# A change to a kernel

A Trainium2 kernel in raw Bass. Each change is traced through the code before it is run; then its result is given, and at the end why.

## The inputs

From the reference program:

~~~python
kernel_name = 'mk_gnn_resnorm_d4_gnn_r8_17ee26'
~~~

The reference program's inputs, by name, type and shape:

~~~text
x: float32 [6250, 64]
src: int32 [200000]
dst: int32 [200000]
edge_attr_32: float32 [200000, 32]
edge_attr_4: float32 [200000, 4]
edge_type_33: int32 [200000]
edge_type_64: int32 [200000]
L0_gnn_w1: float32 [32, 32]
L0_gnn_b1: float32 [32]
L0_gnn_w2: float32 [32, 1024]
L0_gnn_b2: float32 [1024]
L1_gnn_weight: float32 [8, 64, 64]
L1_gnn_w_comp: float32 [64, 8]
L1_gnn_loop_weight: float32 [64, 64]
L1_gnn_bias: float32 [64]
L2_gnn_weight: float32 [64, 64]
L2_gnn_bias: float32 [64]
L3_gnn_relation_emb: float32 [32, 64]
~~~

## The kernel

This version passes the check below. Parts that the changes do not touch are left out, as marked.

~~~python
from contextlib import ExitStack
import concourse.bass as bass
from concourse import mybir
ALU = mybir.AluOpType
ACT = mybir.ActivationFunctionType
F32 = mybir.dt.float32
I32 = mybir.dt.int32
U32 = mybir.dt.uint32
BF16 = mybir.dt.bfloat16
AX = mybir.AxisListType.X
P = 128
N, D, E = 6250, 64, 200000
NC = (N + P - 1) // P
NPAD = NC * P
LAST = N - (NC - 1) * P
EP = 125
ET = E // EP
GS = 2 * P
BG = 8
BT = 2 * BG
NG = -(-(E + NC * (GS - 1)) // GS)
NB = -(-NG // BG)
NB += NB % 2
NG = NB * BG
NT = NG * 2
SLOTS = NG * GS
MUL, HID, SH, NBAS, NREL1 = 16, 32, 4, 8, 64
NREL3 = 32
RA = 48
R_SH, R_SRC, R_LANE, R_COEF = 32, 36, 37, 40
RB = 4
# ... lines 32 to 39 left out
class Chain:
    def __init__(self, eng, sem):
        self.eng, self.sem, self.n = eng, sem, 0
    def step(self, ins):
        self.n += 1
        ins.then_inc(self.sem, 1)
    def sync(self):
        self.eng.wait_ge(self.sem, self.n)
    def do(self, ins):
        self.step(ins)
        self.sync()
    def restart(self):
        self.eng.sem_clear(self.sem)
        self.n = 0
def hold(eng, turn, sem, val):
    eng.wait_ge(sem, val)
    eng.sem_inc(turn, 1)
def alloc(nc, ctx):
    def sb(name, shape, dt=F32):
        return ctx.enter_context(nc.sbuf_tensor(name, shape, dt))
    def ps(name, shape, dt=F32):
        return ctx.enter_context(nc.psum_tensor(name, shape, dt))
    def sem(name):
        return ctx.enter_context(nc.semaphore(name))
    return sb, ps, sem
def rank_phase(nc, g, x, src, dst, rec_a, rec_b):
    with ExitStack() as ctx:
        sb, ps, sem = alloc(nc, ctx)
# ... lines 68 to 73 left out
        acc = sb("acc", [EP, ET])
# ... lines 75 to 89 left out
        loaded = sem("loaded")
        x_zeroed = sem("x_zeroed")
        filled = sem("filled")
        chain_s = sem("rank_chain")
# ... lines 94 to 99 left out
        block = ctx.enter_context(nc.Block())
        @block.gpsimd
        def _(pool):
            imprecise = dict(allow_small_or_imprecise_dtypes=True)
            pool.iota(g["row"][:, :], [[1, P]], base=0, channel_multiplier=0, **imprecise).then_inc(iota_done, 1)
            pool.iota(g["lane"][:, :], [[1, 1]], base=0, channel_multiplier=1, **imprecise).then_inc(iota_done, 1)
            pool.iota(gidx[:, :], [[1, NG]], base=0, channel_multiplier=0, **imprecise).then_inc(iota_done, 1)
            f = fill[:, :].rearrange("p (n r) -> p n r", r=RA)
            pool.memset(f[:, :, 0:R_LANE], 0.0).then_inc(fill_done, 1)
            pool.memset(f[:, :, R_LANE:R_LANE + 1], -1.0).then_inc(fill_done, 1)
            pool.memset(f[:, :, R_LANE + 1:RA], 0.0).then_inc(fill_done, 1)
            f = fill_b[:, :].rearrange("p (n r) -> p n r", r=RB)
            pool.memset(f[:, :, 0:1], -1.0).then_inc(fill_done, 1)
            pool.memset(f[:, :, 1:RB], 0.0).then_inc(fill_done, 1)
        @block.sync
        def _(sp):
            for k, a in enumerate((dst, src)):
                sp.dma_start(raw[k][:, :], a).then_inc(loaded, 16)
            sp.wait_ge(x_zeroed, 1)
            full = (NC - 1) * P
            sp.dma_start(g["x"][:, 0:NC - 1, :], x[0:full, :].rearrange("(c p) d -> p c d", p=P)).then_inc(loaded, 16)
            sp.dma_start(g["x"][0:LAST, NC - 1, :], x[full:N, :]).then_inc(loaded, 16)
            sp.wait_ge(fill_done, 5)
            per = SLOTS // P // 13
            ra = rec_a.rearrange("(p m n) r -> p m (n r)", p=P, n=13)
            rb = rec_b.rearrange("(p m n) r -> p m (n r)", p=P, n=13 * 8)
            m_a, m_b = per, per // 8
            with sp.Fori(0, m_a) as m:
                sp.dma_start(ra[:, bass.ds(m, 1), :], fill[:, :]).then_inc(filled, 16)
            with sp.Fori(0, m_b) as m:
                sp.dma_start(rb[:, bass.ds(m, 1), :], fill_b[:, :]).then_inc(filled, 16)
            sp.wait_ge(filled, 16 * (m_a + m_b))
            sp.wait_ge(loaded, 64)
        @block.tensor
        def _(pe):
            for k in range(2):
                pe.wait_ge(counted, k + 1)
                pe.matmul(p_small[0:NC, 0:1], count[:, :], g["ones"][0:EP, 0:1], start=True, stop=True).then_inc(totals, 1)
# ... lines 138 to 140 left out
                pe.matmul(p_offs[0:EP, 0:NC], g["tri"][0:EP, 0:EP], count[:, :], start=False, stop=True).then_inc(placed, 1)
# ... lines 142 to 146 left out
        def _(dve):
# ... lines 148 to 155 left out
            dve.wait_ge(loaded, 64)
            for k in range(2):
                ch.step(dve.tensor_scalar(high_i[:, :], raw[k][:, :], 7, None, ALU.arith_shift_right))
                ch.step(dve.tensor_copy(g["node"][k][:, :], raw[k][:, :]))
# ... lines 160 to 163 left out
                ch.do(dve.scalar_tensor_tensor(out=g["low"][k][:, :], in0=high[:, :], scalar=-float(P), in1=g["node"][k][:, :],
                                               op0=ALU.mult, op1=ALU.add))
# ... lines 166 to 168 left out
                    ch.do(dve.tensor_scalar(mask[:, :], high[:, :], g["row"][0:EP, bass.ds(c, 1)], 0.0, ALU.is_equal, ALU.add,
                                            accum_out=count[:, bass.ds(c, 1)]))
# ... lines 171 to 190 left out
                for f in range(PACK - 2, 0, -1):
                    ch.do(dve.scalar_tensor_tensor(out=four[:, :, f], in0=four[:, :, f + 1], scalar=float(2 ** CBITS),
                                                   in1=four[:, :, f], op0=ALU.mult, op1=ALU.add))
                ch.do(dve.scalar_tensor_tensor(out=g["map"][k][:, :], in0=four[:, :, 1], scalar=float(2 ** CBITS),
                                               in1=four[:, :, 0], op0=ALU.mult, op1=ALU.add))
                ch.restart()
                with dve.Fori(0, NC) as c:
                    ch.do(dve.tensor_scalar(mask[:, :], high[:, :], g["row"][0:EP, bass.ds(c, 1)], None, ALU.is_equal))
                    ch.do(dve.tensor_tensor_scan(run[:, :], ones[:, :], mask[:, :], offs[:, bass.ds(c, 1)], ALU.mult, ALU.add))
# ... lines 200 to 230 stand in the diff
        ready = sem("s_ready")
        chain_s = sem("s_chain")
        typed = sem("typed")
        hots = sem("hots")
        edges_done = sem("edges_done")
        deg_done = sem("deg_done")
        acted = sem("acted")
        turn = sem("s_turn")
# ... lines 239 to 255 stand in the diff
            for q in range(2):
                pool.dma_start(scrap[:, q, :], b1).then_inc(sent[q], 16)
            with pool.Fori(0, NBLK // 2) as it:
                for q in range(2):
                    b = it * 2 + q
                    hold(pool, turn, typed, b + 1)
# ... lines 262 to 277 stand in the diff
            pe.sem_inc(deg_done, 1)
            with pe.Fori(0, NBLK // 2) as it:
                for q in range(2):
                    b = it * 2 + q
                    hold(pe, turn, typed, b + 1)
# ... lines 283 to 292 stand in the diff
                        for j in range(C):
                            ins = pe.matmul(p_deg[k][:, 0:NC], ohl[:, k, j, :], ohh[:, k, j, :], start=False,
                                            stop=False, skip_group_check=True)
                    ins.then_inc(deg_done, 1)
        @block.scalar
        def _(act):
            act.sem_inc(acted, 2 * SEED)
# ... lines 300 to 341 stand in the diff
                    for k in range(2):
                        ch.step(dve.tensor_tensor(ohl[:, k, :, :], lane3,
                                                  g["low"][k][:, cols].unsqueeze(2).broadcast_to([EP, C, P]), ALU.is_equal))
                        ch.step(dve.tensor_tensor(ohh[:, k, :, :], chunk3,
                                                  g["high"][k][:, cols].unsqueeze(2).broadcast_to([EP, C, NC]), ALU.is_equal))
                    ch.sync()
                    dve.sem_inc(hots, 1)
                    ch.restart()
            dve.wait_ge(deg_done, NBLK + 1)
# ... lines 351 to 353 left out
def shared(g, names):
    for n in names:
        if n not in g["sems"]:
            g["sems"][n] = g["top"].enter_context(g["nc"].semaphore(n))
# ... lines 358 to 361 left out
        def _(sp):
            for s in sems:
                sp.sem_clear(s)
def bc(ap, shape):
    return ap.broadcast_to(shape)
# ... lines 367 to 371 left out
def norm_phase(nc, g, upd, scale, table, tag, bias=None, relu=False):
    with ExitStack() as ctx:
        sb, ps, sem = alloc(nc, ctx)
        y = sb("y" + tag, [P, NC, D])
        stat = sb("stat" + tag, [P, 4, NC])
        stored = sem("stored" + tag) if table is not None else None
        both = shared(g, ("n_chain", "var_done", "root_done", "x_done"))
        chain_s, var_done, root_done, x_done = both
        ctx.callback(clear_shared, nc, both)
        block = ctx.enter_context(nc.Block())
# ... lines 382 to 404 left out
        def _(act):
            act.wait_ge(var_done, 1)
            act.activation(stat[:, 3, :], stat[:, 2, :], ACT.Sqrt).then_inc(root_done, 1)
        if table is not None:
            @block.sync
            def _(sp):
                sp.wait_ge(x_done, 1)
                store_nodes(sp, table, g["x"], D, stored)
                sp.wait_ge(stored, 32)
def times_phase(nc, g, src, weight, width, dst, tag, w=None):
    with ExitStack() as ctx:
        sb, ps, sem = alloc(nc, ctx)
        K = 7
# ... lines 418 to 422 left out
        loaded = sem("t_loaded" + tag)
        both = shared(g, ("staged", "turn_done", "copied", "out_done", "kept", "t_turn"))
        staged, turn_done, copied, out_done, kept, turn = both
        ctx.callback(clear_shared, nc, both)
        block = ctx.enter_context(nc.Block())
        @block.sync
        def _(sp):
            if weight is not None:
                sp.dma_start(w[:, :], weight).then_inc(loaded, 16)
            else:
                sp.sem_inc(loaded, 16)
            sp.wait_ge(loaded, 16)
        @block.vector
        def _(dve):
            dve.sem_inc(kept, 1)
            with dve.Fori(0, NC // K) as i:
                hold(dve, turn, kept, i + 1)
                dve.tensor_copy(stage[:, :, :], src[:, bass.ds(i * K, K), 0:D]).then_inc(staged, 1)
                hold(dve, turn, out_done, i + 1)
                dve.tensor_copy(dst[:, bass.ds(i * K, K), 0:width],
                                p_out[:, 0:K * width].rearrange("p (k d) -> p k d", d=width)).then_inc(kept, 1)
        @block.tensor
        def _(pe):
            pe.wait_ge(loaded, 16)
            with pe.Fori(0, NC // K) as i:
                hold(pe, turn, staged, i + 1)
                for k in range(K):
                    ins = pe.transpose(p_turn[:, k, :], stage[:, k, :], g["ident"][:, :])
                ins.then_inc(turn_done, 1)
                hold(pe, turn, copied, i + 1)
                for k in range(K):
                    ins = pe.matmul(p_out[:, k * width:(k + 1) * width], turned[:, k, :], w[:, :], start=True, stop=True)
                ins.then_inc(out_done, 1)
        @block.scalar
        def _(act):
            with act.Fori(0, NC // K) as i:
                hold(act, turn, turn_done, i + 1)
                act.activation(turned[:, 0:K, :], p_turn[:, 0:K, :], ACT.Copy).then_inc(copied, 1)
# ... lines 461 to 466 left out
def chunks(eng, gmap, word):
    v = eng.value_load(gmap[0:1, bass.ds(word, 1)], min_val=0, max_val=2 ** (CBITS * PACK) - 1)
    regs = [eng.to_reg((v >> (CBITS * f)) & (2 ** CBITS - 1)) for f in range(PACK)]
    return [eng.bass.s_assert_within(eng.snap(r), 0, NC - 1,
                                     skip_runtime_bounds_check_because="the map's entries are made with a minimum with NC - 1")
            for r in regs]
def add_groups(dve, ch, chunk, acc, part):
# ... lines 474 to 484 stand in the diff
        ident_b = sb("l0_ident_b", [P, P], BF16)
        h_stack = [sb(f"h_stack{q}", [P, BT, 2, 3, KH], BF16) for q in range(2)]
# ... lines 487 to 492 stand in the diff
        vec = sb("vec", [P, BT, 3 * MUL])
        hid_t = [sb(f"hid_t{q}", [3 * KH, 4, 2, P], BF16) for q in range(2)]
        prod = [sb(f"prod{k}", [P, 96, MUL]) for k in range(3)]
        red = sb("red", [P, BT, 96])
        msg = sb("msg", [P, BT, D])
        p_turn = ps("l0_turn", [3 * KH, 4, 2, P], BF16)
        p_rad = [ps(f"p_rad{q}", [P, COLS]) for q in range(2)]
# ... lines 500 to 505 stand in the diff
        block = ctx.enter_context(nc.Block())
        ra = rec_a.rearrange("(n p k) r -> p n (k r)", p=P, k=2)
        @block.sync
        def _(sp):
            sp.dma_start(w2s[0:HID, :], w2).then_inc(loaded, 16)
            sp.dma_start(w2s[HID:HID + 1, :], b2).then_inc(loaded, 16)
            sp.wait_ge(w_split, 1)
# ... lines 513 to 524 stand in the diff
            for q in range(2):
                ch.step(pool.memset(h_stack[q][:, :, 0, :, HID:KH], 1.0))
# ... lines 527 to 570 stand in the diff
            with act.Fori(0, NB) as b:
                for k in range(BT // 4):
                    hold(act, turn, turned, b * (BT // 4) + k + 1)
                    hold(act, turn, rad_done, b * BT + 4 * k + 1)
                    act.activation(hid_t[k % 2][:, :, :, :], p_turn[:, :, :, :], ACT.Copy).then_inc(kept, 1)
        @block.tensor
        def _(pe):
# ... lines 578 to 581 left out
            Q = BT // 4
            def turn_quad(b, q, k):
                hold(pe, turn, kept, b * Q + (k + SEED))
                for j in range(4):
                    for i in range(2):
                        ins = pe.transpose(p_turn[:, j, i, :], h_stack[q][:, 4 * k + j, i, :, :].rearrange("p a c -> p (a c)"),
                                           ident_b[:, :])
                ins.then_inc(turned, 1)
            def tile(b, j):
                hold(pe, turn, tile_done, b * BT + (j + 1))
                for i in range(2):
                    for h in range(2):
                        ins = pe.matmul(p_rad[j % 2][:, h * 512:(h + 1) * 512], hid_t[j // 4 % 2][:, j % 4, i, :],
                                        w_stack[i][:, h * 512:(h + 1) * 512], start=(i == 0), stop=(i == 1))
                ins.then_inc(rad_done, 1)
# ... lines 597 to 603 left out
            def body(b, q, it, left):
# ... lines 605 to 614 left out
                for j in range(BT):
                    ins = pe.matmul(p_sum[:, j // 2, :], hot[q][:, j, :], msg[:, j, :], start=(j % 2 == 0), stop=(j % 2 == 1))
                ins.then_inc(sum_done, 1)
# ... lines 618 to 620 left out
        def _(dve):
# ... lines 622 to 625 left out
            dve.wait_ge(loaded, 32)
# ... lines 627 to 636 left out
            lane3 = bc(g["row"][:, :].unsqueeze(1), [P, BT, P])
            dve.sem_inc(tile_done, SEED)
            dve.sem_inc(rec_used, SEED)
            def hots(q, trip):
                dve.wait_ge(rec_in[q], trip * 16 + 16)
# ... lines 642 to 651 left out
            def reduce(j, behind):
                dve.wait_ge(chain_s, ch.n - behind)
                ch.step(dve.tensor_reduce(red[:, j, :], prod[j % 3][:, :, :], AX, ALU.add))
            EARLY = BG + 2
            def first_tiles(b, q, add=lambda k: None):
                dve.wait_ge(feat_done, b + 1)
                products(b, q, 0)
                products(b, q, 1)
                dve.wait_ge(chain_s, ch.n - 2)
                dve.sem_inc(tile_done, 1)
                reduce(0, 2)
                dve.wait_ge(chain_s, ch.n - 1)
                dve.sem_inc(tile_done, 1)
                for j in range(2, EARLY):
                    products(b, q, j)
                    reduce(j - 1, 2)
                    dve.wait_ge(chain_s, ch.n - 1)
                    dve.sem_inc(tile_done, 1)
                    add(j - 2)
            def body(b, q, it, left):
                for j in range(EARLY, BT):
                    products(b, q, j)
                    reduce(j - 1, 2)
                    dve.wait_ge(chain_s, ch.n - 1)
# ... lines 676 to 679 left out
                sh1 = rec[q][:, :, R_SH + 1:R_SH + SH]
# ... lines 681 to 684 left out
                dve.sem_inc(rec_used, 1)
# ... lines 686 to 710 left out
def relation_phase(nc, g, table, rec_a, z):
    with ExitStack() as ctx:
        sb, ps, sem = alloc(nc, ctx)
        idx = [sb(f"l1_idx{q}", [P, BT], U32) for q in range(2)]
        coef = [sb(f"coef{q}", [P, BT, NBAS]) for q in range(2)]
        hot = [sb(f"l1_hot{q}", [P, BT, P]) for q in range(2)]
        xg = [sb(f"l1_xg{q}", [P, BT, D]) for q in range(2)]
# ... lines 718 to 720 left out
        gathered = [sem(f"l1_gathered{q}") for q in range(2)]
        hot_done, outer_done, sum_done, block_done, turn, chain_s, pc, added = (
            sem("l1_" + n) for n in ("hot_done", "outer_done", "sum_done", "block_done", "turn", "chain", "pool_chain", "added"))
        block = ctx.enter_context(nc.Block())
        ra = rec_a.rearrange("(n p k) r -> p n k r", p=P, k=2)
        @block.sync
        def _(sp):
            with sp.Fori(0, NB // 2) as it:
                for q in range(2):
                    b = it * 2 + q
                    sp.wait_ge(block_done, b + 1)
                    for k in range(2):
                        sp.dma_start(coef[q][:, :, :].rearrange("p (n k) r -> p n k r", k=2)[:, :, k, :],
                                     ra[:, bass.ds(b * BG, BG), k, R_COEF:RA]).then_inc(coef_in[q], 16)
        @block.gpsimd
        def _(pool):
            ch = Chain(pool, pc)
            with pool.Fori(0, NB // 2) as it:
                for q in range(2):
                    b = it * 2 + q
                    hold(pool, turn, block_done, b + 1)
                    ch.do(pool.tensor_copy(idx[q][:, :], g["src_a"][:, bass.ds(b * BT, BT)]))
                    ch.restart()
                    for j in range(BT):
                        pool.indirect_dma_start(xg[q][:, j, :], None, table[:, :],
                                                bass.IndirectOffsetOnAxis(ap=idx[q][:, j:j + 1], axis=0)).then_inc(gathered[q], 16)
        @block.tensor
        def _(pe):
            pe.sem_inc(sum_done, SEED)
            with pe.Fori(0, NB // 2) as it:
                for q in range(2):
                    b = it * 2 + q
                    hold(pe, turn, hot_done, b + 1)
                    for k in range(BG):
                        hold(pe, turn, outer_done, b * BG + (k + 1))
                        hold(pe, turn, added, b * BG + (k + 1))
                        for j in range(2):
                            ins = pe.matmul(p_sum[k % 4][:, :], hot[q][:, 2 * k + j, :],
# ... lines 759 to 769 left out
                ch.do(dve.tensor_tensor(hot[q][:, :, :], lane3, bc(g["lane_a"][:, bass.ds(b * BT, BT)].unsqueeze(2), [P, BT, P]),
                                        ALU.is_equal))
# ... lines 772 to 808 left out
def basis_phase(nc, g, z, wt, acc):
    with ExitStack() as ctx:
        sb, ps, sem = alloc(nc, ctx)
        K = NBAS * D // P
# ... lines 813 to 817 left out
        loaded, staged, turn_done, copied, out_done, kept, turn = (sem("b_" + n) for n in (
            "loaded", "staged", "turn_done", "copied", "out_done", "kept", "turn"))
        block = ctx.enter_context(nc.Block())
        @block.sync
        def _(sp):
            sp.dma_start(w[:, :, :], wt.rearrange("(k p) d -> p k d", p=P)).then_inc(loaded, 16)
            sp.wait_ge(loaded, 16)
        @block.vector
        def _(dve):
            dve.sem_inc(kept, 1)
            with dve.Fori(0, NC) as i:
                hold(dve, turn, kept, i + 1)
                dve.tensor_copy(stage[:, :, :].rearrange("p k d -> p (k d)").unsqueeze(1), z[:, bass.ds(i, 1), :]).then_inc(staged, 1)
                hold(dve, turn, out_done, i + 1)
                at = acc[:, bass.ds(i, 1), :]
                dve.tensor_tensor(at, at, p_out[:, :].unsqueeze(1), ALU.add).then_inc(kept, 1)
        @block.tensor
        def _(pe):
            pe.wait_ge(loaded, 16)
            with pe.Fori(0, NC) as i:
                hold(pe, turn, staged, i + 1)
                for k in range(K):
                    ins = pe.transpose(p_turn[:, k, :], stage[:, k, :], g["ident"][:, :])
                ins.then_inc(turn_done, 1)
                hold(pe, turn, copied, i + 1)
                for k in range(K):
                    ins = pe.matmul(p_out[:, :], turned[:, k, :], w[:, k, :], start=(k == 0), stop=(k == K - 1))
                ins.then_inc(out_done, 1)
        @block.scalar
        def _(act):
            with act.Fori(0, NC) as i:
                hold(act, turn, turn_done, i + 1)
                act.activation(turned[:, :, :], p_turn[:, :, :], ACT.Copy).then_inc(copied, 1)
def bias_phase(nc, g, bias, row, tag):
    with ExitStack() as ctx:
        _, _, sem = alloc(nc, ctx)
        done = sem("bias_in" + tag)
        block = ctx.enter_context(nc.Block())
        @block.sync
        def _(sp):
            sp.dma_start(row[:, :], bias.broadcast_to([P, D])).then_inc(done, 16)
            sp.wait_ge(done, 16)
def spread_phase(nc, g, table, acc):
    with ExitStack() as ctx:
        sb, ps, sem = alloc(nc, ctx)
        idx = [sb(f"l2_idx{q}", [P, BT], U32) for q in range(2)]
        hot = [sb(f"l2_hot{q}", [P, BT, P]) for q in range(2)]
        xg = [sb(f"l2_xg{q}", [P, BT, D]) for q in range(2)]
        p_sum = [ps(f"l2_sum{q}", [P, BG, D]) for q in range(2)]
        gathered = [sem(f"l2_gathered{q}") for q in range(2)]
        hot_done, sum_done, added, turn, chain_s, pc = (
            sem("l2_" + n) for n in ("hot_done", "sum_done", "added", "turn", "chain", "pool_chain"))
        block = ctx.enter_context(nc.Block())
        @block.gpsimd
        def _(pool):
            ch = Chain(pool, pc)
            with pool.Fori(0, NB // 2) as it:
                for q in range(2):
                    b = it * 2 + q
                    hold(pool, turn, sum_done, b + 1)
                    ch.do(pool.tensor_copy(idx[q][:, :], g["src_a"][:, bass.ds(b * BT, BT)]))
                    ch.restart()
                    for j in range(BT):
                        pool.indirect_dma_start(xg[q][:, j, :], None, table[:, :],
                                                bass.IndirectOffsetOnAxis(ap=idx[q][:, j:j + 1], axis=0)).then_inc(gathered[q], 16)
# ... lines 883 to 916 left out
        _, _, sem = alloc(nc, ctx)
        chain_s, rooted, degreed, h_done, stored = (sem("sc_" + n) for n in ("chain", "rooted", "degreed", "h_done", "stored"))
        block = ctx.enter_context(nc.Block())
        @block.vector
        def _(dve):
            ch = Chain(dve, chain_s)
            ch.do(dve.tensor_scalar(g["stat"][:, :], g["deg"][1][:, :], 1.0, None, ALU.add))
            dve.sem_inc(degreed, 1)
            dve.wait_ge(rooted, 1)
            ch.do(dve.reciprocal(g["dis"][:, :], g["stat"][:, :]))
            ch.do(dve.tensor_tensor(h[:, :, :], h[:, :, :], bc(g["dis"][:, :].unsqueeze(2), [P, NC, D]), ALU.mult))
            dve.sem_inc(h_done, 1)
        @block.scalar
        def _(act):
            act.wait_ge(degreed, 1)
            act.activation(g["stat"][:, :], g["stat"][:, :], ACT.Sqrt).then_inc(rooted, 1)
        @block.sync
        def _(sp):
            sp.wait_ge(h_done, 1)
            store_nodes(sp, table, h, D, stored)
            sp.wait_ge(stored, 32)
def in_norm_phase(nc, g):
    with ExitStack() as ctx:
        _, _, sem = alloc(nc, ctx)
        chain_s = sem("in_chain")
        block = ctx.enter_context(nc.Block())
        @block.vector
        def _(dve):
            ch = Chain(dve, chain_s)
            ch.do(dve.tensor_scalar(g["stat"][:, :], g["deg"][0][:, :], 1.0, None, ALU.add))
            ch.do(dve.reciprocal(g["stat"][:, :], g["stat"][:, :]))
def add_phase(nc, acc, h, tag):
    with ExitStack() as ctx:
        _, _, sem = alloc(nc, ctx)
        done = sem("add_done" + tag)
        block = ctx.enter_context(nc.Block())
        @block.vector
        def _(dve):
            dve.tensor_tensor(acc[:, :, :], acc[:, :, :], h[:, :, :], ALU.add).then_inc(done, 1)
            dve.wait_ge(done, 1)
def load_src_order(nc, g, rec_b, rel_emb, rel_tab, rel_t):
    with ExitStack() as ctx:
        sb, ps, sem = alloc(nc, ctx)
        rec = sb("b_rec", [P, NG, 2, RB])
        sq = sb("rel_sq", [NREL3, D])
        p_rel = ps("p_rel", [D, NREL3])
        rec_in, rel_in, chain_s, squared, rooted, turned = (sem("ld_" + n) for n in (
            "rec_in", "rel_in", "chain", "squared", "rooted", "turned"))
        block = ctx.enter_context(nc.Block())
        @block.sync
        def _(sp):
            sp.dma_start(rel_tab[:, 0:D], rel_emb).then_inc(rel_in, 16)
            sp.dma_start(rec[:, :, :, :].rearrange("p n k r -> p n (k r)"),
                         rec_b.rearrange("(n p k) r -> p n (k r)", p=P, k=2)).then_inc(rec_in, 16)
        @block.tensor
        def _(pe):
            pe.wait_ge(rel_in, 16)
            pe.transpose(p_rel[:, :], rel_tab[:, 0:D], g["ident"][0:NREL3, 0:NREL3]).then_inc(turned, 1)
        @block.scalar
        def _(act):
            act.wait_ge(squared, 1)
            act.activation(rel_tab[:, D + 1:D + 2], sq[:, 0:1], ACT.Sqrt).then_inc(rooted, 1)
# ... lines 979 to 997 left out
        sb, ps, sem = alloc(nc, ctx)
        sq = sb("pt_sq" + tag, [P, NC, D])
        t = sb("pt_t" + tag, [P, 6, NC])
        stored = sem("pt_stored" + tag)
        both = shared(g, ("pt_chain", "pt_squared", "pt_rooted", "pt_warped", "pt_done"))
        chain_s, squared, rooted, warped, done = both
        ctx.callback(clear_shared, nc, both)
        block = ctx.enter_context(nc.Block())
# ... lines 1006 to 1031 left out
        def _(act):
            act.wait_ge(squared, 1)
            act.activation(t[:, 2, :], t[:, 1, :], ACT.Sqrt).then_inc(rooted, 1)
            act.wait_ge(rooted, 1)
            act.activation(t[:, 4, :], t[:, 2, :], ACT.Tanh).then_inc(warped, 1)
            act.activation(t[:, 5, :], t[:, 2, :], ACT.Exp, scale=-2.0).then_inc(warped, 1)
        @block.sync
        def _(sp):
            sp.wait_ge(done, 1)
            store_nodes(sp, table, tab, TW, stored)
            sp.wait_ge(stored, 32)
def hop_phase(nc, g, tab, rel_tab, table, acc, tag):
    with ExitStack() as ctx:
        sb, ps, sem = alloc(nc, ctx)
        W, Q = 2 * BT, BT // 2
        NW = NT // W
        idx = [sb(f"h_idx{q}" + tag, [P, W], U32) for q in range(2)]
# ... lines 1049 to 1063 left out
        gathered = [sem(f"h_gathered{q}" + tag) for q in range(2)]
# ... lines 1065 to 1069 left out
        block = ctx.enter_context(nc.Block())
# ... lines 1071 to 1371 left out
def unit_phase(nc, g, acc, ent, tab, tag):
    with ExitStack() as ctx:
        sb, ps, sem = alloc(nc, ctx)
# ... lines 1375 to 1377 left out
        chain_s, squared, rooted = both
        ctx.callback(clear_shared, nc, both)
        block = ctx.enter_context(nc.Block())
# ... lines 1381 to 1395 left out
        def _(act):
            act.wait_ge(squared, 1)
            act.activation(t[:, 1, :], t[:, 0, :], ACT.Sqrt).then_inc(rooted, 1)
def copy_phase(nc, pairs, tag):
    with ExitStack() as ctx:
        _, _, sem = alloc(nc, ctx)
        done = sem("copy_done" + tag)
        block = ctx.enter_context(nc.Block())
        @block.vector
        def _(dve):
            for a, b in pairs:
                dve.tensor_copy(a, b).then_inc(done, 1)
            dve.wait_ge(done, len(pairs))
def run(nc, x, src, dst, ea_t, ea4, type33, type64, w1, b1, w2, b2, wt, w_comp, loop_w, bias1, w_l2, bias2, rel_emb, out):
# ... lines 1410 to 1415 stand in the diff
        sb, _, _ = alloc(nc, top)
        g = {"nc": nc, "top": top, "sems": {}, "x": sb("x_nodes", [P, NC, D]), "row": sb("row", [P, P]), "lane": sb("lane", [P, 1]),
             "ident": sb("ident", [P, P]), "inv_out": sb("inv_out", [P, NC]), "map": [None, sb("map1", [1, NG // PACK], I32)]}
        acc = sb("acc_nodes", [P, NC, D])
        with ExitStack() as early:
            sbe, _, _ = alloc(nc, early)
# ... lines 1422 to 1425 left out
            g["deg"] = [sbe(f"deg{k}", [P, NC]) for k in range(2)]
            g["map"][0] = sbe("map0", [1, NG // PACK], I32)
            with ExitStack() as mid:
                sbm, _, _ = alloc(nc, mid)
                for name in ("node", "low", "high"):
# ... lines 1431 to 1441 stand in the diff
                z = sbl("basis_sums", [P, NC, NBAS * D])
                relation_phase(nc, g, x1_tab, rec_a, z)
                times_phase(nc, g, g["x"], loop_w, D, acc, "1")
                basis_phase(nc, g, z, wt, acc)
            bias_phase(nc, g, bias1, bias, "1")
# ... lines 1447 to 1500 left out
~~~

## The check

Each version is built for the chip and then run in the instruction-level simulator with its race detector on. The run must end, and the outputs must be finite and agree with the reference within bounds. A version can fail by a data race, a semaphore race, a deadlock, NaN or inf, wrong values, a read of memory that it has not written, or a refusal by the build. The simulator fills memory that was never written with NaN and refuses most reads of bytes that still belong to an earlier tile. The race detector takes semaphore waits and drains, with what follows from them, as order. Queue order serves between TensorE's matmuls and transposes, except in the row-tile case below; on another engine it does not order a compute instruction's write after an earlier compute instruction's read, whatever the distance. It also counts as data races, when nothing orders them, two engines on one PSUM bank and 32-partition quadrant, reads included; two matmuls from different row tiles of one tiling mode into one bank and quadrant; and two Pool instructions in which different Q7 cores both read or both write the same 16 partitions, the cores being counted from each operand's start partition. A wait on an engine's compute instruction covers its earlier compute instructions. Most reads of SBUF or PSUM bytes last written under another tensor's name are refused, padding included.

## Change 1, to the kernel above

~~~diff
--- before.py
+++ after.py
@@ -200,31 +200,55 @@
                     ch.do(dve.copy_predicated(acc[:, :], mask[:, :].bitcast(U32), run[:, :]))
                     ch.restart()
                 ch.do(dve.tensor_scalar(g["slot"][k][:, :], acc[:, :], -1.0, None, ALU.add))
-def scatter_phase(nc, g, ea_t, ea4, type64, type33, w1, b1, w_comp, rec_a, rec_b):
+def stage_phase(nc, g, type33, stage_b):
+    with ExitStack() as ctx:
+        sb, _, sem = alloc(nc, ctx)
+        t33 = sb("t33", [EP, ET], I32)
+        rel = sb("rel", [EP, ET])
+        neg = sb("neg", [EP, ET])
+        staged = sb("staged_b", [EP, ET, RB])
+        loaded, chain_s, packed, stored = (sem("st_" + n) for n in ("loaded", "chain", "packed", "stored"))
+        block = ctx.enter_context(nc.Block())
+        @block.sync
+        def _(sp):
+            sp.dma_start(t33[:, :], type33).then_inc(loaded, 16)
+            sp.wait_ge(packed, 1)
+            sp.dma_start(stage_b[:, :, :], staged[:, :, :]).then_inc(stored, 16)
+            sp.wait_ge(stored, 16)
+        @block.vector
+        def _(dve):
+            ch = Chain(dve, chain_s)
+            ch.step(dve.tensor_copy(staged[:, :, 0], g["low"][1][:, :]))
+            ch.step(dve.tensor_copy(staged[:, :, 1], g["node"][0][:, :]))
+            ch.step(dve.tensor_copy(staged[:, :, 3].bitcast(U32), g["slot"][1][:, :]))
+            dve.wait_ge(loaded, 16)
+            ch.do(dve.tensor_scalar(rel[:, :], t33[:, :], -1.0, None, ALU.add))
+            ch.do(dve.tensor_scalar(neg[:, :], rel[:, :], 0.0, float(NREL3), ALU.is_lt, ALU.mult))
+            ch.do(dve.tensor_tensor(staged[:, :, 2], rel[:, :], neg[:, :], ALU.add))
+            dve.sem_inc(packed, 1)
+def scatter_phase(nc, g, ea_t, ea4, type64, w1, b1, w_comp, rec_a):
     with ExitStack() as ctx:
         sb, ps, sem = alloc(nc, ctx)
         C = 16
         NBLK = ET // C
         W = C * EP
-        w1s = sb("w1s", [HID + 1, HID])
-        wcs = sb("wcs", [NREL1, NBAS])
-        zeros = sb("zeros", [P, P])
+        K_ONE = NREL1 + HID
+        K_ALL = K_ONE + 1
+        M_ALL = HID + NBAS
+        w_all = sb("w_all", [K_ALL, M_ALL])
+        zeros = sb("zeros", [P, P], BF16)
+        row_b = sb("row_b", [EP, P], BF16)
         scrap = sb("scrap", [1, 2, HID])
-        t33 = sb("t33", [EP, ET], I32)
-        rel = sb("rel", [EP, ET])
-        neg = sb("neg", [EP, ET])
-        eat = [sb(f"eat{q}", [HID + 1, W]) for q in range(2)]
+        kinds = [sb(f"kinds{q}", [K_ALL, W]) for q in range(2)]
         t64 = [sb(f"t64_{q}", [NREL1, W], I32) for q in range(2)]
-        oht = [sb(f"oht{q}", [NREL1, W]) for q in range(2)]
         rec = [sb(f"rec{q}", [EP, C, RA]) for q in range(2)]
-        rcb = [sb(f"rcb{q}", [EP, C, RB]) for q in range(2)]
-        slot = [sb(f"slot{q}", [EP, 2, C], U32) for q in range(2)]
-        ohl = sb("ohl", [EP, 2, C, P])
-        ohh = sb("ohh", [EP, 2, C, NC])
-        p_hid = [ps(f"p_hid{q}", [P, C, HID]) for q in range(2)]
-        p_coef = [ps(f"p_coef{q}", [P, 512]) for q in range(2)]
+        slot = [sb(f"slot{q}", [EP, C], U32) for q in range(2)]
+        ohl = sb("ohl", [EP, 2, C, P], BF16)
+        ohh = sb("ohh", [EP, 2, C, NC], BF16)
+        p_all = [ps(f"p_all{q}", [P, 2, 512]) for q in range(2)]
         p_deg = [ps(f"p_deg{k}", [P, 512]) for k in range(2)]
         loaded = sem("s_loaded")
+        w_zeroed = sem("s_w_zeroed")
         in_loaded = [sem(f"in_loaded{q}") for q in range(2)]
         sh_loaded = [sem(f"sh_loaded{q}") for q in range(2)]
         sent = [sem(f"sent{q}") for q in range(2)]
@@ -239,17 +263,17 @@
         block = ctx.enter_context(nc.Block())
         @block.sync
         def _(sp):
-            sp.dma_start(w1s[0:HID, :], w1).then_inc(loaded, 16)
-            sp.dma_start(w1s[HID:HID + 1, :], b1).then_inc(loaded, 16)
-            sp.dma_start(wcs[:, :], w_comp).then_inc(loaded, 16)
-            sp.dma_start(t33[:, :], type33).then_inc(loaded, 16)
+            sp.wait_ge(w_zeroed, 1)
+            sp.dma_start(w_all[0:NREL1, HID:M_ALL], w_comp).then_inc(loaded, 16)
+            sp.dma_start(w_all[NREL1:K_ONE, 0:HID], w1).then_inc(loaded, 16)
+            sp.dma_start(w_all[K_ONE:K_ALL, 0:HID], b1).then_inc(loaded, 16)
             with sp.Fori(0, NBLK // 2) as it:
                 for q in range(2):
                     b = it * 2 + q
                     sp.wait_ge(edges_done, b + 1)
-                    sp.dma_start(eat[q][0:HID, :], ea_t[:, bass.ds(b * W, W)]).then_inc(in_loaded[q], 16)
+                    sp.dma_start(kinds[q][NREL1:K_ONE, :], ea_t[:, bass.ds(b * W, W)]).then_inc(in_loaded[q], 16)
                     sp.dma_start(t64[q][:, :], type64[:, bass.ds(b * W, W)].broadcast_to([NREL1, W])).then_inc(in_loaded[q], 16)
-                    sp.wait_ge(sent[q], it * (32 * C) + 16)
+                    sp.wait_ge(sent[q], it * (16 * C) + 16)
                     sp.dma_start(rec[q][:, :, R_SH:R_SH + SH], ea4[:, bass.ds(b * C, C), :]).then_inc(sh_loaded[q], 16)
         @block.gpsimd
         def _(pool):
@@ -262,16 +286,14 @@
                     hold(pool, turn, acted, 2 * b + 2 + 2 * SEED)
                     hold(pool, turn, sh_loaded[q], it * 16 + 16)
                     for j in range(C):
-                        pool.indirect_dma_start(rec_a[:, :], bass.IndirectOffsetOnAxis(ap=slot[q][:, 0, j:j + 1], axis=0),
+                        pool.indirect_dma_start(rec_a[:, :], bass.IndirectOffsetOnAxis(ap=slot[q][:, j:j + 1], axis=0),
                                                 rec[q][:, j, :], None).then_inc(sent[q], 16)
-                        pool.indirect_dma_start(rec_b[:, :], bass.IndirectOffsetOnAxis(ap=slot[q][:, 1, j:j + 1], axis=0),
-                                                rcb[q][:, j, :], None).then_inc(sent[q], 16)
             for q in range(2):
-                pool.wait_ge(sent[q], 16 + 32 * C * (NBLK // 2))
+                pool.wait_ge(sent[q], 16 + 16 * C * (NBLK // 2))
         @block.tensor
         def _(pe):
             pe.wait_ge(ready, 1)
-            pe.wait_ge(loaded, 64)
+            pe.wait_ge(loaded, 48)
             for k in range(2):
                 pe.matmul(p_deg[k][:, 0:NC], zeros[:, :], zeros[:, 0:NC], start=True, stop=False, skip_group_check=True)
             pe.sem_inc(edges_done, SEED)
@@ -283,10 +305,8 @@
                     hold(pe, turn, in_loaded[q], it * 32 + 32)
                     hold(pe, turn, acted, 2 * b + 2)
                     for j in range(C):
-                        pe.matmul(p_hid[q][0:EP, j, :], eat[q][:, j * EP:(j + 1) * EP], w1s[:, :], start=True, stop=True)
-                    for j in range(C):
-                        ins = pe.matmul(p_coef[q][0:EP, j * NBAS:(j + 1) * NBAS], oht[q][:, j * EP:(j + 1) * EP], wcs[:, :],
-                                        start=True, stop=True)
+                        ins = pe.matmul(p_all[q][0:EP, j // 8, (j % 8) * M_ALL:(j % 8 + 1) * M_ALL], kinds[q][:, j * EP:(j + 1) * EP],
+                                        w_all[:, :], start=True, stop=True)
                     ins.then_inc(edges_done, 1)
                     hold(pe, turn, hots, b + 1)
                     for k in range(2):
@@ -300,42 +320,38 @@
             with act.Fori(0, NBLK // 2) as it:
                 for q in range(2):
                     b = it * 2 + q
+                    p4 = p_all[q][0:EP, :, 0:8 * M_ALL].rearrange("p h (c m) -> p h c m", m=M_ALL)
+                    r4 = rec[q][:, :, :].rearrange("p (h c) r -> p h c r", h=2)
                     hold(act, turn, edges_done, b + 1 + SEED)
-                    hold(act, turn, sent[q], it * (32 * C) + 16)
-                    act.activation(rec[q][:, :, 0:HID], p_hid[q][0:EP, :, :], ACT.Silu).then_inc(acted, 1)
-                    act.activation(rec[q][:, :, R_COEF:RA], p_coef[q][0:EP, 0:C * NBAS].rearrange("p (c b) -> p c b", b=NBAS),
-                                   ACT.Copy).then_inc(acted, 1)
+                    hold(act, turn, sent[q], it * (16 * C) + 16)
+                    act.activation(r4[:, :, :, 0:HID], p4[:, :, :, 0:HID], ACT.Silu).then_inc(acted, 1)
+                    act.activation(r4[:, :, :, R_COEF:RA], p4[:, :, :, HID:M_ALL], ACT.Copy).then_inc(acted, 1)
         @block.vector
         def _(dve):
             ch = Chain(dve, chain_s)
+            ch.do(dve.memset(w_all[:, :], 0.0))
+            dve.sem_inc(w_zeroed, 1)
             ch.step(dve.memset(zeros[:, :], 0.0))
+            ch.step(dve.tensor_copy(row_b[:, :], g["row"][0:EP, :]))
             for q in range(2):
-                ch.step(dve.memset(eat[q][HID:HID + 1, :], 1.0))
+                ch.step(dve.memset(kinds[q][K_ONE:K_ALL, :], 1.0))
                 ch.step(dve.memset(rec[q][:, :, :], 0.0))
-                ch.step(dve.memset(rcb[q][:, :, :], 0.0))
-            dve.wait_ge(loaded, 64)
-            ch.do(dve.tensor_scalar(rel[:, :], t33[:, :], -1.0, None, ALU.add))
-            ch.do(dve.tensor_scalar(neg[:, :], rel[:, :], 0.0, float(NREL3), ALU.is_lt, ALU.mult))
-            ch.do(dve.tensor_tensor(rel[:, :], rel[:, :], neg[:, :], ALU.add))
+            ch.sync()
             ch.restart()
             dve.sem_inc(ready, 1)
-            lane3 = g["row"][0:EP, :].unsqueeze(1).broadcast_to([EP, C, P])
-            chunk3 = g["row"][0:EP, 0:NC].unsqueeze(1).broadcast_to([EP, C, NC])
+            lane3 = row_b[:, :].unsqueeze(1).broadcast_to([EP, C, P])
+            chunk3 = row_b[:, 0:NC].unsqueeze(1).broadcast_to([EP, C, NC])
             with dve.Fori(0, NBLK // 2) as it:
                 for q in range(2):
                     b = it * 2 + q
                     cols = bass.ds(b * C, C)
                     dve.wait_ge(in_loaded[q], it * 32 + 32)
                     dve.wait_ge(edges_done, b + 1)
-                    ch.step(dve.tensor_scalar(oht[q][:, :], t64[q][:, :], g["lane"][0:NREL1, 0:1], None, ALU.is_equal))
-                    dve.wait_ge(sent[q], it * (32 * C) + 16)
+                    ch.step(dve.tensor_scalar(kinds[q][0:NREL1, :], t64[q][:, :], g["lane"][0:NREL1, 0:1], None, ALU.is_equal))
+                    dve.wait_ge(sent[q], it * (16 * C) + 16)
                     ch.step(dve.tensor_scalar(rec[q][:, :, R_SRC], g["node"][1][:, cols], 0.0, None, ALU.add))
                     ch.step(dve.tensor_scalar(rec[q][:, :, R_LANE], g["low"][0][:, cols], 0.0, None, ALU.add))
-                    ch.step(dve.tensor_scalar(rcb[q][:, :, 0], g["low"][1][:, cols], 0.0, None, ALU.add))
-                    ch.step(dve.tensor_scalar(rcb[q][:, :, 1], g["node"][0][:, cols], 0.0, None, ALU.add))
-                    ch.step(dve.tensor_scalar(rcb[q][:, :, 2], rel[:, cols], 0.0, None, ALU.add))
-                    for k in range(2):
-                        ch.step(dve.tensor_copy(slot[q][:, k, :], g["slot"][k][:, cols]))
+                    ch.step(dve.tensor_copy(slot[q][:, :], g["slot"][0][:, cols]))
                     ch.sync()
                     dve.sem_inc(typed, 1)
                     dve.wait_ge(deg_done, b + 1)
@@ -474,11 +490,12 @@
     for k, c in enumerate(chunk):
         at = acc[:, bass.ds(c, 1), :]
         ch.do(dve.tensor_tensor(at, at, part(k), ALU.add))
-def product_phase(nc, g, x, w2, b2, rec_a, acc):
+def product_phase(nc, g, x, w2, b2, rec_a, stage_b, rec_b, acc):
     with ExitStack() as ctx:
         sb, ps, sem = alloc(nc, ctx)
         COLS = 4 * MUL * MUL
         KH = HID + 1
+        SB = ET // BT
         w2s, w_rest = sb("w2s", [KH, COLS]), sb("w_rest", [KH, COLS])
         w_part = [sb(f"w_part{k}", [KH, COLS], BF16) for k in range(3)]
         w_stack = [sb(f"w_stack{k}", [3 * KH, COLS], BF16) for k in range(2)]
@@ -487,6 +504,7 @@
         h_rest = sb("h_rest", [P, BT, HID])
         rec = [sb(f"l0_rec{q}", [P, BT, RA]) for q in range(2)]
         idx = [sb(f"l0_idx{q}", [P, BT], U32) for q in range(2)]
+        rcb = [sb(f"l0_rcb{q}", [EP, BT, RB]) for q in range(2)]
         hot = [sb(f"l0_hot{q}", [P, BT, P]) for q in range(2)]
         xg = [sb(f"l0_xg{q}", [P, BT, D]) for q in range(2)]
         feat = [sb(f"feat{q}", [P, BT, 6, MUL]) for q in range(2)]
@@ -500,6 +518,7 @@
         p_sum = ps("l0_sum", [P, BG, D])
         loaded, rec_in = sem("l0_loaded"), [sem(f"rec_in{q}") for q in range(2)]
         gathered = [sem(f"l0_gathered{q}") for q in range(2)]
+        rcb_in, rcb_sent = [sem(f"rcb_in{q}") for q in range(2)], [sem(f"rcb_sent{q}") for q in range(2)]
         turned, kept, rad_done, tile_done, msg_done, sum_done, rec_used, w_done, turn, chain_s, pc, feat_done, split_done, w_split, w_stacked, added = (
             sem("l0_" + n) for n in ("turned", "kept", "rad_done", "tile_done", "msg_done", "sum_done",
                                      "rec_used", "w_done", "turn", "chain", "pool_chain", "feat_done", "split_done", "w_split", "w_stacked", "added"))
@@ -513,12 +532,21 @@
             for k, parts in enumerate(((0, 1, 2), (0, 1, 0))):
                 for i, part in enumerate(parts):
                     sp.dma_start(w_stack[k][i * KH:(i + 1) * KH, :], w_part[part][:, :]).then_inc(w_stacked, 16)
-            with sp.Fori(0, NB // 2) as it:
+            def load(it, q):
+                b = it * 2 + q
+                sp.wait_ge(rec_used, b + 1)
+                sp.dma_start(rec[q][:, :, :].rearrange("p (n k) r -> p n (k r)", k=2),
+                             ra[:, bass.ds(b * BG, BG), :]).then_inc(rec_in[q], 16)
+            for q in range(2):
+                sp.dma_start(rcb[q][:, :, :], stage_b[:, q * BT:(q + 1) * BT, :]).then_inc(rcb_in[q], 16)
+            with sp.Fori(0, SB // 2 - 1) as it:
                 for q in range(2):
-                    b = it * 2 + q
-                    sp.wait_ge(rec_used, b + 1)
-                    sp.dma_start(rec[q][:, :, :].rearrange("p (n k) r -> p n (k r)", k=2),
-                                 ra[:, bass.ds(b * BG, BG), :]).then_inc(rec_in[q], 16)
+                    load(it, q)
+                    sp.wait_ge(rcb_sent[q], it * (16 * BT) + 16 * BT)
+                    sp.dma_start(rcb[q][:, :, :], stage_b[:, bass.ds((it * 2 + (q + 2)) * BT, BT), :]).then_inc(rcb_in[q], 16)
+            with sp.Fori(SB // 2 - 1, NB // 2) as it:
+                for q in range(2):
+                    load(it, q)
         @block.gpsimd
         def _(pool):
             ch = Chain(pool, pc)
@@ -527,44 +555,56 @@
                 ch.step(pool.memset(h_stack[q][:, :, 1, :, HID:KH], 0.0))
             ch.sync()
             ch.restart()
-            with pool.Fori(0, NB // 2) as it:
+            def one(it, q, scattering):
+                b = it * 2 + q
+                hold(pool, turn, rec_in[q], it * 16 + 16)
+                hid, s0, s1 = rec[q][:, :, 0:HID], h_stack[q][:, :, 0, :, 0:HID], h_stack[q][:, :, 1, :, 0:HID]
+                ch.do(pool.tensor_copy(s0[:, :, 0, :], hid))
+                ch.step(pool.tensor_tensor(h_rest[:, :, :], hid, s0[:, :, 0, :], ALU.subtract))
+                ch.step(pool.tensor_copy(s0[:, :, 1, :], s0[:, :, 0, :]))
+                ch.step(pool.tensor_copy(s0[:, :, 2, :], s0[:, :, 0, :]))
+                ch.sync()
+                ch.do(pool.tensor_copy(s1[:, :, 0, :], h_rest[:, :, :]))
+                ch.step(pool.tensor_tensor(s1[:, :, 2, :], h_rest[:, :, :], s1[:, :, 0, :], ALU.subtract))
+                ch.step(pool.tensor_copy(s1[:, :, 1, :], s1[:, :, 0, :]))
+                ch.sync()
+                pool.sem_inc(split_done, 1)
+                ch.step(pool.tensor_copy(idx[q][:, :], rec[q][:, :, R_SRC]))
+                ch.step(pool.tensor_copy(g["src_a"][:, bass.ds(b * BT, BT)], rec[q][:, :, R_SRC]))
+                ch.step(pool.tensor_copy(g["lane_a"][:, bass.ds(b * BT, BT)], rec[q][:, :, R_LANE]))
+                ch.sync()
+                for j in range(BT):
+                    pool.indirect_dma_start(xg[q][:, j, :], None, x[:, :],
+                                            bass.IndirectOffsetOnAxis(ap=idx[q][:, j:j + 1], axis=0)).then_inc(gathered[q], 16)
+                if scattering:
+                    hold(pool, turn, rcb_in[q], it * 16 + 16)
+                    for j in range(BT):
+                        pool.indirect_dma_start(rec_b[:, :], bass.IndirectOffsetOnAxis(ap=rcb[q][:, j, 3:4].bitcast(U32), axis=0),
+                                                rcb[q][:, j, :], None).then_inc(rcb_sent[q], 16)
+                hold(pool, turn, gathered[q], it * (16 * BT) + 16 * BT)
+                f, r = feat[q], rec[q]
+                x0 = xg[q][:, :, 0:MUL]
+                x1 = xg[q][:, :, MUL:D].rearrange("p t (u i) -> p t u i", i=3)
+                sh0, sh1 = r[:, :, R_SH:R_SH + 1], r[:, :, R_SH + 1:R_SH + SH]
+                v4 = vec[:, :, :].rearrange("p t (u i) -> p t u i", i=3)
+                ch.step(pool.tensor_tensor(v4, x1, bc(sh1.unsqueeze(2), [P, BT, MUL, 3]), ALU.mult))
+                ch.step(pool.tensor_tensor(f[:, :, 0, :], x0, bc(sh0, [P, BT, MUL]), ALU.mult))
+                ch.step(pool.tensor_copy(f[:, :, 2, :], x0))
+                for i in range(3):
+                    ch.step(pool.tensor_tensor(f[:, :, 3 + i, :], x1[:, :, :, i], bc(sh0, [P, BT, MUL]), ALU.mult))
+                ch.sync()
+                ch.do(pool.tensor_tensor(f[:, :, 1, :], v4[:, :, :, 0], v4[:, :, :, 1], ALU.add))
+                ch.do(pool.tensor_tensor(f[:, :, 1, :], f[:, :, 1, :], v4[:, :, :, 2], ALU.add))
+                pool.sem_inc(feat_done, 1)
+                ch.restart()
+            with pool.Fori(0, SB // 2) as it:
                 for q in range(2):
-                    b = it * 2 + q
-                    hold(pool, turn, rec_in[q], it * 16 + 16)
-                    hid, s0, s1 = rec[q][:, :, 0:HID], h_stack[q][:, :, 0, :, 0:HID], h_stack[q][:, :, 1, :, 0:HID]
-                    ch.do(pool.tensor_copy(s0[:, :, 0, :], hid))
-                    ch.step(pool.tensor_tensor(h_rest[:, :, :], hid, s0[:, :, 0, :], ALU.subtract))
-                    ch.step(pool.tensor_copy(s0[:, :, 1, :], s0[:, :, 0, :]))
-                    ch.step(pool.tensor_copy(s0[:, :, 2, :], s0[:, :, 0, :]))
-                    ch.sync()
-                    ch.do(pool.tensor_copy(s1[:, :, 0, :], h_rest[:, :, :]))
-                    ch.step(pool.tensor_tensor(s1[:, :, 2, :], h_rest[:, :, :], s1[:, :, 0, :], ALU.subtract))
-                    ch.step(pool.tensor_copy(s1[:, :, 1, :], s1[:, :, 0, :]))
-                    ch.sync()
-                    pool.sem_inc(split_done, 1)
-                    ch.step(pool.tensor_copy(idx[q][:, :], rec[q][:, :, R_SRC]))
-                    ch.step(pool.tensor_copy(g["src_a"][:, bass.ds(b * BT, BT)], rec[q][:, :, R_SRC]))
-                    ch.step(pool.tensor_copy(g["lane_a"][:, bass.ds(b * BT, BT)], rec[q][:, :, R_LANE]))
-                    ch.sync()
-                    for j in range(BT):
-                        pool.indirect_dma_start(xg[q][:, j, :], None, x[:, :],
-                                                bass.IndirectOffsetOnAxis(ap=idx[q][:, j:j + 1], axis=0)).then_inc(gathered[q], 16)
-                    hold(pool, turn, gathered[q], it * (16 * BT) + 16 * BT)
-                    f, r = feat[q], rec[q]
-                    x0 = xg[q][:, :, 0:MUL]
-                    x1 = xg[q][:, :, MUL:D].rearrange("p t (u i) -> p t u i", i=3)
-                    sh0, sh1 = r[:, :, R_SH:R_SH + 1], r[:, :, R_SH + 1:R_SH + SH]
-                    v4 = vec[:, :, :].rearrange("p t (u i) -> p t u i", i=3)
-                    ch.step(pool.tensor_tensor(v4, x1, bc(sh1.unsqueeze(2), [P, BT, MUL, 3]), ALU.mult))
-                    ch.step(pool.tensor_tensor(f[:, :, 0, :], x0, bc(sh0, [P, BT, MUL]), ALU.mult))
-                    ch.step(pool.tensor_copy(f[:, :, 2, :], x0))
-                    for i in range(3):
-                        ch.step(pool.tensor_tensor(f[:, :, 3 + i, :], x1[:, :, :, i], bc(sh0, [P, BT, MUL]), ALU.mult))
-                    ch.sync()
-                    ch.do(pool.tensor_tensor(f[:, :, 1, :], v4[:, :, :, 0], v4[:, :, :, 1], ALU.add))
-                    ch.do(pool.tensor_tensor(f[:, :, 1, :], f[:, :, 1, :], v4[:, :, :, 2], ALU.add))
-                    pool.sem_inc(feat_done, 1)
-                    ch.restart()
+                    one(it, q, True)
+            with pool.Fori(SB // 2, NB // 2) as it:
+                for q in range(2):
+                    one(it, q, False)
+            for q in range(2):
+                pool.wait_ge(rcb_sent[q], 16 * BT * (SB // 2))
         @block.scalar
         def _(act):
             act.sem_inc(kept, SEED)
@@ -1410,6 +1450,7 @@
     def dram(name, shape):
         return nc.dram_tensor(name, shape, F32, kind="Internal").ap()
     rec_a, rec_b = dram("rec_a", (SLOTS, RA)), dram("rec_b", (SLOTS, RB))
+    stage_b = dram("stage_b", (EP, ET, RB))
     x1_tab, h2_tab = dram("x1_tab", (NPAD, D)), dram("h2_tab", (NPAD, D))
     ball = [dram(f"ball{k}", (NPAD, TW)) for k in range(2)]
     with ExitStack() as top:
@@ -1431,11 +1472,12 @@
                     g[name] = [sbm(f"{name}{k}", [EP, ET]) for k in range(2)]
                 g["slot"] = [sbm(f"slots{k}", [EP, ET], U32) for k in range(2)]
                 rank_phase(nc, g, x, src, dst, rec_a, rec_b)
-                scatter_phase(nc, g, ea_t, ea4, type64, type33, w1, b1, w_comp, rec_a, rec_b)
+                stage_phase(nc, g, type33, stage_b)
+                scatter_phase(nc, g, ea_t, ea4, type64, w1, b1, w_comp, rec_a)
             g["src_a"] = sbe("src_a", [P, NT], U32)
             g["lane_a"] = sbe("lane_a", [P, NT])
             bias = sbe("bias", [P, D])
-            product_phase(nc, g, x, w2, b2, rec_a, acc)
+            product_phase(nc, g, x, w2, b2, rec_a, stage_b, rec_b, acc)
             norm_phase(nc, g, acc, g["inv_out"], x1_tab, "0")
             with ExitStack() as low:
                 sbl, _, _ = alloc(nc, low)
~~~

### Trace

1. Hunks in order.
 - After `rank_phase`: a new `stage_phase` with t33, rel, neg, staged [125,1600,4] and four semaphores. It writes DRAM `stage_b`.
 - `scatter_phase` allocations: w_all [97,40], kinds[q] [97,2000], BF16 zeros, row_b, ohl and ohh, slot [125,16], p_all[q] [128,2,512], and w_zeroed.
 - Scatter sync and pool: three weight loads; only rec_a is scattered, with `sent` counted by 16*C.
 - Scatter tensor and scalar: one matmul per j with K=97 and N=40; `loaded` is 48; ACT reads 4-D views.
 - Scatter vector: memset of w_all, a row_b copy, a memset of kinds row 96; the type and rcb work is gone.
 - `product_phase`: rcb[q], rcb_in, rcb_sent; sync and pool loops split at 49 and 50; pool scatters rec_b.
 - `run`: stage_b, and the calls.

2. Constants: ET=1600, C=BT=16, so NBLK=100 and SB=100. (200000+49*255)/256 rounds up to 831 groups, so NB=104, NG=832, SLOTS=212992, and NB//2=52.

3. Are all bytes of `staged` written before the store? Columns 0, 1 and 3 come from three `ch.step` instructions and column 2 from the last `ch.do`. The first `ch.do` waits for chain value 4, the last for 6, then `dve.sem_inc(packed, 1)`. rel is complete before neg, and neg before column 2. The sync engine waits on packed, stores, and waits for stored 16. Full coverage, and the block ends only after that.

4. Does the slot survive as bits inside an F32 tile? `staged[:, :, 3].bitcast(U32)` takes a U32 source. The Trainium skill (VectorE) gives exact integers below 2^24, and 212991 is below that. The DMAs are F32 to F32, hence plain copies, and the index is read through `.bitcast(U32)` again. The pattern is a tiny finite float, not NaN. Column 3 of rec_b now holds it instead of 0. The reader's deciding lines in `load_src_order` are left out; the printed writers use columns 0 to 2 for lane, node and relation. The low, node and slot inputs are finished in `rank_phase`.

5. w_all: `ch.do(memset)` then w_zeroed; sync waits for it before three DMAs into rows 0:64 columns 32:40, rows 64:96 columns 0:32, and row 96 columns 0:32. Three times 16 is 48, which is PE's wait. Old DVE wait on 64 is gone, but DVE reads none of these weights. The zero blocks make columns 0:32 equal ea·w1+b1 and columns 32:40 the w_comp row. Nothing leaks between them, since the inputs are finite.

6. kinds[q]: rows 0:64 by DVE, 64:96 by DMA, row 96 by memset at start partition 96. Block 0: sync waits edges_done 1, which only PE's seed after `ready` supplies. In general the wait b+1 needs block b-2's last main matmul when SEED is 2 (its line is left out; its uses here are unchanged). PE waits both typed b+1 and in_loaded it*32+32, so all 97 rows are there. t64 is reloaded only after the matmuls of the previous user, which follow typed. No overlap remains.

7. PSUM: could a 40-column output cross a bank? j%8=7 ends at 320 of 512 floats, and j//8 picks the bank. p_all takes 4 banks, p_deg 2, total 6 of 8. Each matmul is its own start/stop group, so clearing the bank's bits loses no sum. ACT's last read of p_all[q] raises acted; PE waits 2*b+2, both reads of block b-2. The other q sits in other banks. ACT spans two banks in one instruction, which the Trainium skill (advanced details) permits on trn2. p4 has three free dims, h step 512, c step 40, m step 1; r4 splits 16 as 2 by 8, matching slot order j.

8. BF16 one-hots: row_b holds 0..127 exactly, and 0/1 outputs are exact. Both operands of each p_deg matmul are BF16, accumulation is fp32 in PSUM. zeros and row_b are complete at `ch.sync()` before ready. ohh rows start at multiples of 98 bytes, a multiple of the 2-byte element. The in1 tensors stay fp32, converted on read; DVE computes in fp32. K is 97, 125 or 128, all reaching the full row span from partition 0.

9. sent[q]: seed 16, then 16 scatters of 16 per trip, 256 = 16*C. Trip 0 waits 16, trip 25 waits 6416, trip 49 waits 12560; final 12816 = 16+256*50. The slot and rec rewrites sit behind the same wait. Pool reads after typed, acted and sh_loaded. Columns 38 and 39 keep the memset zeros. No rcb wait is left behind.

10. Product sync loop: initial loads bring stage blocks 0 and 1. Trip 0, q=0 brings block 2 after rcb_sent[0] reaches 256; trip 24, q=1 waits 6400 and brings block 51; trip 48, q=1 waits 12544 and brings block 99, columns 1584:1600, inside 1600. Each rcb_in[q] totals 50*16=800. Pool trip 49 waits 800. Then `Fori(49, 52)` loads blocks 98..103 of rec. The counts meet exactly.

11. Can rcb be overwritten while being scattered, or a partial count satisfy the wait? All 16 scatters of the trip must be complete to reach it*256+256, because the next trip's scatters need rcb_in, issued after that wait. So no later increment can fill in for an earlier one. The same reasoning clears rcb_in of a semaphore race.

12. Could the extra sync wait close a cycle? Before load(b) sync now waits for the scatter of b-1. That scatter sits in `one(b-1)`, whose needs are rec_in of b-1 (already issued), its own gathers issued first, and rcb_in. It does not wait for rec_in of b. Suspicion: DVE's body for b-2 runs first tiles of b-1 and needs feat_done of b-1; this too needs only load b-1. DVE's rec_used then releases load(b). At b=1: load 0, pool scatters block 0, rcb_sent 256, load 1 with rec_used seeded. At the end, pool trip 49 uses rcb already loaded and rec from the second sync loop. The chain moves forward on every block.

13. Pool's two loops: `one` ends with `ch.restart()`, so the second loop begins at chain 0. gathered continues with it=50: 12800+256, consistent with 50 trips of 256 before. The body order is otherwise that of the removed block. The ending waits 256*50=12800 on both rcb_sent, so rec_b is complete before the phase closes. Fill of rec_b ended in `rank_phase` through `filled`. Destination slots are unique per edge.

14. Legality and space: the index view is [125,1] at 4-byte alignment and indirect DMA is issued from GpSimd. rcb adds 512 bytes; scatter shrinks; stage adds 44800 bytes beside about 78 KB of live node, edge and slot tiles, well under the 208 KiB. Nine more semaphore names are added. Whether ids are recycled is not printed, so the total cannot be formed.

15. Weighing: no fault was found. The riskiest access is the reload of rcb[q] while scatters read data and indices from it, closed by `sp.wait_ge(rcb_sent[q], it * (16 * BT) + 16 * BT)`. What remains uncertain is the unseen reader of column 3 and the semaphore total. The forecast is that the version passes.

Verdict before the run: it passes the check (chance of passing: 84 in 100).

### Result

The version passed the check. It also gave the right result on a Trainium2 chip.

## Why change 1 passed

A near version produced NaN or inf:

~~~text
NonfiniteError: stage_b has 8000 nan elements, 100%
~~~

From that version to this one:

~~~diff
--- before.py
+++ after.py
@@ -214,5 +214,5 @@
             sp.dma_start(t33[:, :], type33).then_inc(loaded, 16)
             sp.wait_ge(packed, 1)
-            sp.dma_start(stage_b[:, 0:ET, :], staged[:, :, :]).then_inc(stored, 16)
+            sp.dma_start(stage_b[:, :, :], staged[:, :, :]).then_inc(stored, 16)
             sp.wait_ge(stored, 16)
         @block.vector
@@ -540,14 +540,12 @@
             for q in range(2):
                 sp.dma_start(rcb[q][:, :, :], stage_b[:, q * BT:(q + 1) * BT, :]).then_inc(rcb_in[q], 16)
-            with sp.Fori(0, SB // 2) as it:
+            with sp.Fori(0, SB // 2 - 1) as it:
                 for q in range(2):
                     load(it, q)
                     sp.wait_ge(rcb_sent[q], it * (16 * BT) + 16 * BT)
                     sp.dma_start(rcb[q][:, :, :], stage_b[:, bass.ds((it * 2 + (q + 2)) * BT, BT), :]).then_inc(rcb_in[q], 16)
-            with sp.Fori(SB // 2, NB // 2) as it:
+            with sp.Fori(SB // 2 - 1, NB // 2) as it:
                 for q in range(2):
                     load(it, q)
-            for q in range(2):
-                sp.wait_ge(rcb_in[q], 16 + 16 * (SB // 2))
         @block.gpsimd
         def _(pool):
@@ -1453,5 +1451,5 @@
         return nc.dram_tensor(name, shape, F32, kind="Internal").ap()
     rec_a, rec_b = dram("rec_a", (SLOTS, RA)), dram("rec_b", (SLOTS, RB))
-    stage_b = dram("stage_b", (EP, ET + 2 * BT, RB))
+    stage_b = dram("stage_b", (EP, ET, RB))
     x1_tab, h2_tab = dram("x1_tab", (NPAD, D)), dram("h2_tab", (NPAD, D))
     ball = [dram(f"ball{k}", (NPAD, TW)) for k in range(2)]
~~~

The easiest place to break is the prefetch that runs two blocks ahead: `stage_b[:, bass.ds((it * 2 + (q + 2)) * BT, BT), :]`. With ET=1600 and BT=16, SB is 100. `sp.Fori(0, SB // 2 - 1)` makes 49 trips, so the last request is it=48, q=1: block 99, columns 1584:1600. All of these come from `sp.dma_start(stage_b[:, :, :], staged[:, :, :])`, whose four columns are all written before `packed`.

The near version ran `sp.Fori(0, SB // 2)`. Its trip 49 asked for blocks 100 and 101, columns 1600:1632. Its DRAM tensor was widened to `ET + 2 * BT`, so the reads were in bounds, but the store filled only `0:ET`. One such read is 125 × 16 × 4 = 8000 elements, all unwritten, which matches "8000 nan elements, 100%". The message names `stage_b` but not the DMA. Block 100 is likely the one met first.

The deciding rule comes from the check: never-written memory is filled with NaN. The message shows that a DMA reading it is rejected, although `pool.Fori(0, SB // 2)` scatters only blocks 0 to 99.

The second sync loop starts at `SB // 2 - 1`, so rec blocks 98 to 103 are still loaded. Each `rcb_in[q]` ends at 50 × 16 = 800, which is what Pool's trip 49 needs.

The trace in hindsight. The forecast was right. Step 10 decided it: "block 99, columns 1584:1600, inside 1600", together with step 3's "Full coverage". Those two close exactly what the near version broke. Step 15 ranked the `rcb_sent` reload as riskiest. The near run exercised the end of the prefetch instead, and removing that wait was not run.



Three points rested on left-out lines: SEED being 2 in step 6, the reader of column 3 in step 4, and DVE's calls of `first_tiles` in step 12. The pass settles that column 3's bits, the semaphore total and the SBUF space are acceptable to the check. The separate chip run gave the right result too.

To carry over. When a loop prefetches blocks ahead, work out the last trip's block index against what was actually written, not only against the tensor's allocated size. Then check that the shortened loop's leftover work and semaphore totals still match the consumer.
